# A change to a kernel

A Trainium2 kernel in raw Bass. Each change is traced through the code before it is run; then its result is given, and at the end why.

## The inputs

From the reference program:

~~~python
kernel_name = 'mk_vit_tower_cls_d1_tok_img256_r4_d1f86f'
~~~

The reference program's inputs, by name, type and shape:

~~~text
x: float32 [64, 64, 64, 1]
cls_tok: float32 [1, 1, 64]
L0_tok_p_w: float32 [3, 32]
L0_tok_p_b: float32 [32]
L0_tok_fw1: float32 [4, 32, 32, 12, 12, 2]
L0_tok_fw2: float32 [4, 32, 32, 12, 12, 2]
L0_tok_w_w: float32 [4, 32, 32]
L0_tok_w_b: float32 [4, 32]
L0_tok_bn_g: float32 [4, 32]
L0_tok_bn_b: float32 [4, 32]
L0_tok_q_w: float32 [32, 1]
L0_tok_q_b: float32 [1]
L0_attn_kln_weight: float32 [8, 1, 8]
L0_attn_kln_bias: float32 [8, 1, 8]
L0_attn_vln_weight: float32 [8, 1, 8]
L0_attn_vln_bias: float32 [8, 1, 8]
L0_ffn_router_w: float32 [8, 64]
L0_ffn_w1: float32 [8, 64, 64]
L0_ffn_b1: float32 [8, 64]
L0_ffn_w2: float32 [8, 64, 64]
L0_ffn_b2: float32 [8, 64]
~~~

## The kernel

This version passes the check below. Parts that the changes do not touch are left out, as marked.

~~~python
import numpy as np
import concourse.bass as bass
from concourse import mybir
from contextlib import ExitStack
BATCH, SIDE, CHANNELS, LAYERS = 64, 64, 32, 4
KX_HALF, KY = 12, 12
KX = 2 * KX_HALF
POSITIONS = SIDE * SIDE
QUAD = 4
QUADS = BATCH // QUAD
PAIRS = QUADS // 2
FEATURE_ROWS = 3
BN_EPS = 1e-5
HEADS, HEAD_DIM = 8, 8
DIM = HEADS * HEAD_DIM
EXPERTS = 8
TOKENS = SIDE + 1
LN_EPS = 1e-5
SLOTS = BATCH // 2 + 1
# ... lines 20 to 49 left out
def shape_tables():
# ... lines 51 to 55 left out
    ident = np.eye(128, dtype=np.float32)
# ... lines 57 to 59 left out
    heads = (head[:, None] == head[None, :]).astype(np.float32) / np.float32(TOKENS)
    heads = np.concatenate([heads, heads])
# ... lines 62 to 65 left out
def tower_kernel(nc, images, p_rows, p_cols, mode_w, conv_w, layer_cols, q_cols, cls_tok, head_rows,
# ... lines 67 to 70 left out
    AX = mybir.AxisListType
    raw_d = nc.dram_tensor("raw_maps", [LAYERS, QUADS, 128, POSITIONS], fp32, kind="Internal").ap()
    mixed_d = nc.dram_tensor("mixed_modes", [2 * KX, KY // 2, CHANNELS, 2 * BATCH], fp32, kind="Internal").ap()
    half_d = nc.dram_tensor("half_inverse", [KY * 2, 4, 16, BATCH * CHANNELS], fp32, kind="Internal").ap()
    tok_d = nc.dram_tensor("token_maps", [BATCH, 8, 512], fp32, kind="Internal").ap()
    ctx = ExitStack()
    with ctx:
        def sem(name):
# ... lines 79 to 92 stand in the diff
        at_part = take(2 * 48 * CHANNELS)
        at_w = take(2 * KX * 64)
        at_w2 = take(KX * 64)
        at_img = take(POSITIONS)
        at_half = take(2 * 2048)
        vin = [view(at_in + s * POSITIONS, POSITIONS) for s in range(2)]
        vmap = [view(at_map + s * POSITIONS, POSITIONS) for s in range(2)]
        modes = view(at_modes, KX * KY * BATCH).rearrange("p (y x b) -> p y x b", y=KY, x=KX)
        part = [view(at_part + s * 48 * CHANNELS, 48 * CHANNELS).rearrange("p (k c) -> p k c", c=CHANNELS)
# ... lines 102 to 120 left out
        ident, average, image_of = masks[:, 0:128], masks[:, 128:256], masks[:, 256:288]
        head_mask, falling = masks[:, 288:352], masks[:, 352:360]
# ... lines 123 to 136 left out
        qbias = view(take(1), 1)
        eps_col = view(take(1), 1)
        hrow = [view(at_map + s * 1024, 1024) for s in range(2)]
        tables_in = sem("tables_in")
        zeroed = sem("zeroed")
        grids_in = sem("grids_in")
        layer_in = sem("layer_in")
        t_ready = sem("t_ready")
        t_prod = sem("t_prod")
        e_copied = sems("e_copied")
        ld = [sems("ld_a"), sems("ld_b")]
        relu_done = sem("relu_done")
        transposed = sem("transposed")
        dft_full = sem("dft_full")
        part_a, part_v = sem("part_a"), sem("part_v")
        xs_full = sem("xs_full")
        modes_a, modes_v = sem("modes_a"), sem("modes_v")
        w_in = sems("w_in", 4)
        signed = sem("signed")
# ... lines 156 to 167 left out
        bn_v, bn_p, bn_s = sem("bn_v"), sem("bn_p"), sem("bn_s")
        bn_ready = sem("bn_ready")
        vchain = sem("vchain")
        proj_full, proj_ev, proj_st = sems("proj_full"), sems("proj_ev"), sems("proj_st")
        passed = sem("passed")
        from_one = [dft_full, xs_full, modes_a, modes_v, *out_ev, *stat_done, *map_st, *proj_ev, *proj_st]
        def past(n):
            return n + 1
        at_tail = at_small - 4 * SLOTS - 3 * SLOTS * HEADS
# ... lines 177 to 205 stand in the diff
        ln_sum, ln_root = sem("ln_sum"), sem("ln_root")
        n1_ready, kv_ready = sem("n1_ready"), sem("kv_ready")
# ... lines 208 to 223 stand in the diff
        def wait_full(eng, k):
# ... lines 225 to 352 stand in the diff
                    begin(k)
                    for c in range(0, n, 512):
                        w = min(512, n - c)
                        last = nc.tensor.matmul(ps[:, bank(k) + c // 512, 0:w], pick[0:24, 128 * p:128 * p + 128],
                                                combt[0:24, at + c:at + c + w], start=True, stop=True)
# ... lines 358 to 427 stand in the diff
            fall = falling.unsqueeze(1).broadcast_to([128, SLOTS, EXPERTS])
            logits = ps[:, bank(J_LOG), 0:SLOTS * EXPERTS]
            link(nc.vector.reduce_max(s1, e3(logits), AX.X))
            nc.vector.tensor_tensor(e3(g1), e3(logits), wide(s1), ALU.subtract).then_inc(job_ev[J_LOG % 2], 1)
            wait_evacuated(dve, J_LOG)
            dve.wait_ge(exp_out, 1)
            link(nc.vector.reduce_sum(s1, e3(g2), AX.X))
# ... lines 435 to 442 stand in the diff
            link(nc.vector.tensor_tensor(first, key, wide(s2), ALU.is_equal))
            link(nc.vector.scalar_tensor_tensor(out=other, in0=first, scalar=-2.0, in1=e3(g1), op0=ALU.mult,
                                                op1=ALU.add))
            link(nc.vector.reduce_max(s3, other, AX.X))
            link(nc.vector.tensor_tensor(flag, other, wide(s3), ALU.is_equal))
            link(nc.vector.tensor_tensor(key, flag, fall, ALU.mult))
            link(nc.vector.reduce_max(s2, key, AX.X))
# ... lines 450 to 454 left out
            link(nc.vector.reciprocal(s2, s4))
            link(nc.vector.tensor_tensor(flag, key, wide(s2), ALU.mult))
            def three(value, rest, half, outs):
                link(nc.vector.tensor_copy(half, value))
                link(nc.vector.tensor_copy(outs[0], half))
                link(nc.vector.tensor_tensor(rest, value, half, ALU.subtract))
                link(nc.vector.tensor_copy(half, rest))
# ... lines 462 to 470 stand in the diff
                    wait_full(dve, k)
# ... lines 472 to 481 stand in the diff
        def raw_half(l, q, h):
            if isinstance(l, int) and isinstance(q, int):
                return raw_d[l, q, :, 2048 * h:2048 * h + 2048]
            return raw_d[bass.ds(l, 1), bass.ds(q, 1), :, 2048 * h:2048 * h + 2048].rearrange("a b p n -> (a b p) n")
        def half(tile, h):
            return tile[:, 2048 * h:2048 * h + 2048]
        def y_step(l, q):
# ... lines 489 to 500 left out
        def _(sp):
            for s in from_one:
                sp.sem_inc(s, 1)
            for dst, src in ((img[0:BATCH, :], images), (fy.rearrange("p h n -> p (h n)"), fy_d), (fx, fx_d),
                             (ix[0:96, :], ix_d), (iy[0:96, :], iy_d), (masks, masks_d), (qcols, q_cols),
                             (pcol[0:32, :], p_cols), (p0, p_rows[0:1, :].broadcast_to([128, 32]))):
                sp.dma_start(dst, src).then_inc(tables_in, 16)
            sp.wait_ge(zeroed, 4)
            sp.dma_start(img[BATCH:BATCH + FEATURE_ROWS, :], grids_d).then_inc(grids_in, 16)
            sp.dma_start(prow[BATCH:BATCH + FEATURE_ROWS, :], p_rows[1:4, :]).then_inc(grids_in, 16)
            def layer_tables(l):
                for j in range(QUAD):
                    src = conv_w[l] if isinstance(l, int) else \
                        conv_w[bass.ds(l, 1), :, :].rearrange("a c o -> (a c) o")
                    sp.dma_start(wbd[32 * j:32 * j + 32, 32 * j:32 * j + 32], src).then_inc(layer_in, 16)
                src = layer_cols[l] if isinstance(l, int) else \
                    layer_cols[bass.ds(l, 1), :, :].rearrange("a p n -> (a p) n")
                sp.dma_start(lcols, src).then_inc(layer_in, 16)
            def weights(l, ky):
                src = mode_w[l, ky] if isinstance(l, int) else \
# ... lines 521 to 523 left out
            def mix(l):
# ... lines 525 to 540 left out
                sp.wait_ge(dft_full, past(2 * y_step(l, QUADS)))
                apart(sp)
                weights(l, 3)
                for p in range(KY // 2):
# ... lines 545 to 547 left out
                    for m in range(2):
                        for ri in range(2):
                            k = ri * KX + m * KX_HALF
                            sp.dma_start(mixed_d[k:k + KX_HALF, p, :, :].rearrange("k o n -> o k n"),
                                         view(at_map + POSITIONS + p % 2 * 1536, 1536)
                                         [64 * m + 32 * ri:64 * m + 32 * ri + 32]
                                         .rearrange("o (k n) -> o k n", n=2 * BATCH)).then_inc(mix_st[p % 2], 16)
# ... lines 555 to 564 left out
            def g_load(q, s):
                for x in range(4):
                    src = half_d[:, x, :, bass.ds(q * 128, 128)]
                    sp.dma_start(gtile[s][24 * x:24 * x + 24], src).then_inc(g_in[s], 16)
            def input_load(l, q, s, h):
                sp.dma_start(half(vin[s], h), raw_half(l - 1, q, h)).then_inc(ld[s][h], 16)
            def output_pass(l, first):
# ... lines 572 to 578 left out
                def steps(it, more):
                    for s in range(2):
                        q = 2 * it + s
                        for h in range(2):
                            if more:
                                sp.wait_ge(out_full[h], QUADS * l + q + 1)
# ... lines 585 to 590 left out
                            sp.wait_ge(out_ev[h], past(QUADS * l + q + 1))
# ... lines 592 to 595 left out
            def spectrum_pass(l):
                for s in range(2):
                    sp.wait_ge(map_st[s], past(32 * PAIRS * l))
# ... lines 599 to 608 left out
                sp.wait_ge(transposed, y_step(l, QUADS - 2) + 1)
# ... lines 610 to 612 left out
                sp.wait_ge(transposed, y_step(l, QUADS - 1) + 1)
# ... lines 614 to 620 left out
                spectrum_pass(l)
                layer_tables(l)
                mix(l)
                output_pass(l, False)
            for s in range(2):
                sp.wait_ge(map_st[s], past(32 * PAIRS * LAYERS))
# ... lines 627 to 646 stand in the diff
            def part_evac(l, q, s, c):
                for h in range(2):
                    act.wait_ge(dft_full, past(2 * c + h + 1))
                    if h == 0 and not isinstance(c, int):
                        act.wait_ge(xs_full, past(x_step(l, q) - 1))
                    for ri in range(2):
                        src = ps[0:64, 2 * h:2 * h + 2, 0:384].rearrange("p b (c n) -> p n b c", c=4)
# ... lines 654 to 657 left out
            def modes_evac(q, s, c):
                act.wait_ge(xs_full, past(c + 1))
                for j in range(2):
                    for ri in range(2):
                        src = ps[32 * j:32 * j + 32, 4 + 2 * s:6 + 2 * s, 0:288]\
                            .rearrange("p h (y r x) -> p h y r x", y=6, r=2)[:, :, :, ri, :]
                        dst = modes[32 * ri:32 * ri + 32, :, :, bass.ds(QUAD * q + j, 1)]\
# ... lines 665 to 688 left out
            def map_evac(l, it, s, h):
                act.wait_ge(out_full[h], QUADS * l + 2 * it + s + 1)
                if h == 0:
                    act.wait_ge(map_st[s], past(32 * (PAIRS * l + it)))
                    act.wait_ge(stat_done[s], past(PAIRS * l + it))
                nc.scalar.copy(half(vmap[s], h).rearrange("p (b n) -> p b n", b=4), ps[:, 4 * h:4 * h + 4, :])\
                    .then_inc(out_ev[h], 1)
            def norm_root(l):
                act.wait_ge(bn_p, 2 * l + 2)
                nc.scalar.activation(tiny[:, 3:4], ps[:, 1, 0:1], ACT.Sqrt, bias=eps_col).then_inc(bn_s, 1)
            act.wait_ge(zeroed, 5)
            part_evac(0, 0, 0, 0)
            act.wait_ge(xs_full, past(1))
            nc.scalar.copy(spect[:, 0:288], ps[:, 4, 0:288]).then_inc(modes_a, 1)
# ... lines 703 to 711 left out
            with act.Fori(1, LAYERS) as l:
                act.wait_ge(bn_ready, l)
# ... lines 714 to 740 left out
                        if not last or n < 4:
                            relu(2 * l - 1, it + n // 4, n % 4 // 2, n % 2)
                with act.Fori(0, PAIRS - 1) as it:
                    output(l, it, False)
                output(l, PAIRS - 1, True)
                norm_root(l)
# ... lines 747 to 758 stand in the diff
            def y_transform(l, q, s, c):
                pe.wait_ge(transposed, c + 1)
                blocks = vmap[s].rearrange("p (h d m) -> p h d m", h=2, d=16)
                for h in range(2):
                    if not isinstance(c, int):
                        pe.wait_ge(part_a, 2 * c + h - 1)
# ... lines 765 to 770 left out
            def x_transform(l, q, s, c, x):
                pe.wait_ge(part_a, 2 * c + 2)
                pe.wait_ge(part_v, 2 * c + 2)
                if not isinstance(x, int):
                    pe.wait_ge(modes_a, past(x - 1))
                    pe.wait_ge(modes_v, past(x - 1))
# ... lines 777 to 781 left out
            def mix(l):
                pe.wait_ge(modes_a, past(x_step(l, QUADS)))
                pe.wait_ge(modes_v, past(x_step(l, QUADS)))
                for what, n in MIX_ORDER:
# ... lines 786 to 797 left out
                    else:
                        pe.wait_ge(kx_in[n % 2], 32 * (RING // 2 * l + n // 2 + 1))
                        rows = kxin[n % 2][0:96].rearrange("k (o e b) -> k e b o", e=2, b=BATCH)
# ... lines 801 to 807 left out
            def map_out(l, it, s, stationary, source, ready):
                for h in range(2):
                    ready(h)
                    pe.wait_ge(out_ev[h], past(QUADS * l + 2 * it + s))
# ... lines 812 to 819 left out
                    if h == 0:
                        pe.wait_ge(g_in[s], 64 * (PAIRS * l + it + 1))
# ... lines 822 to 826 left out
            def norm_sums(l):
                for h in range(2):
                    pe.wait_ge(out_ev[h], past(QUADS * (l + 1)))
# ... lines 830 to 842 left out
            pe.wait_ge(modes_a, past(1))
            pe.wait_ge(modes_v, past(1))
            with pe.Fori(0, PAIRS) as it:
                for s in range(2):
                    pe.wait_ge(e_copied[s], it + 1)
                    pe.wait_ge(modes_a, past(2 * it + s))
# ... lines 849 to 892 left out
        def _(dve):
            links = [0]
            def link(ins):
                links[0] += 1
                ins.then_inc(vchain, 1)
                dve.wait_ge(vchain, links[0])
            def part_evac(l, q, s, c):
                for h in range(2):
# ... lines 901 to 903 left out
                    for ri in range(2):
                        src = ps[64:128, 2 * h:2 * h + 2, 0:384].rearrange("p b (c n) -> p n b c", c=4)
# ... lines 906 to 909 left out
            def modes_evac(q, s, c):
                dve.wait_ge(xs_full, past(c + 1))
                for j in range(2, 4):
                    for ri in range(2):
                        src = ps[32 * j:32 * j + 32, 4 + 2 * s:6 + 2 * s, 0:288]\
                            .rearrange("p h (y r x) -> p h y r x", y=6, r=2)[:, :, :, ri, :]
                        dst = modes[32 * ri:32 * ri + 32, :, :, bass.ds(QUAD * q + j, 1)]\
# ... lines 917 to 1064 left out
def laid_out(x, cls_tok, L0_tok_p_w, L0_tok_p_b, L0_tok_fw1, L0_tok_fw2, L0_tok_w_w, L0_tok_w_b, L0_tok_bn_g,
# ... lines 1066 to 1073 left out
    cols = np.stack([a(L0_tok_w_b), a(L0_tok_bn_g), a(L0_tok_bn_b)], axis=2)
# ... lines 1075 to 1101 left out
~~~

## The check

Each version is built for the chip and then run in the instruction-level simulator with its race detector on. The run must end, and the outputs must be finite and agree with the reference within bounds. A version can fail by a data race, a semaphore race, a deadlock, NaN or inf, wrong values, a read of memory that it has not written, or a refusal by the build. The simulator fills memory that was never written with NaN and refuses most reads of bytes that still belong to an earlier tile.

## Change 1, to the kernel above

~~~diff
--- before.py
+++ after.py
@@ -79,14 +79,21 @@
             return ctx.enter_context(nc.semaphore(name))
         def sems(name, n=2):
             return [sem(f"{name}{i}") for i in range(n)]
-        arena = ctx.enter_context(nc.sbuf_tensor("arena", [128, 53000], fp32))
+        with nc.sbuf_tensor("inputs", [128, 2 * POSITIONS], fp32) as inputs:
+            pass
+        PARTS_R = SLOTS * 128 + 2 * 512 + 2 * EXPERTS
+        parts_r = ctx.enter_context(nc.sbuf_tensor("parts_r", [128, PARTS_R], mybir.dt.float32r))
+        ctx.enter_context(nc.sbuf_tensor("rest_of_inputs", [128, 2 * POSITIONS - PARTS_R], fp32))
+        arena = ctx.enter_context(nc.sbuf_tensor("arena", [128, 53000 - 2 * POSITIONS], fp32))
         ps = ctx.enter_context(nc.psum_tensor("ps", [128, 8, 512], fp32))
         top = [0]
         def take(n):
             top[0] += n
             return top[0] - n
         def view(at, n):
-            return arena[:, at:at + n]
+            if at + n <= 2 * POSITIONS:
+                return inputs[:, at:at + n]
+            return arena[:, at - 2 * POSITIONS:at - 2 * POSITIONS + n]
         at_in = take(2 * POSITIONS)
         at_map = take(2 * POSITIONS)
         at_modes = take(KX * KY * BATCH)
@@ -177,29 +184,40 @@
         COLS = SLOTS * DIM
         MAPS = (BATCH // 2) * DIM
         TCOLS = SLOTS * 128
-        top[0] = 0
         tok = lambda n=COLS: view(take(n), n)
         as_slots = lambda t: t.rearrange("p (s d) -> p s d", d=DIM)
         as_heads = lambda t: t.rearrange("p (g d) -> p g d", d=HEAD_DIM)
-        h0, n1, dev, sq, kk, vk, hsum, h1, n2 = (tok() for _ in range(9))
+        bf16, fp32r = mybir.dt.bfloat16, mybir.dt.float32r
+        top[0] = at_map + 2048
+        h0, n1, dev, sq, kk, vk, hsum = (tok() for _ in range(7))
         n1t = view(take(TCOLS), TCOLS)
-        kvm = view(take(4096), 4096)
-        hid = [view(take(TCOLS), TCOLS) for _ in range(EXPERTS // 2)]
-        clsrow = hid[0][:, 0:4096]
+        hid = [n1t] + [view(take(TCOLS), TCOLS) for _ in range(EXPERTS // 2 - 1)]
         hrows = view(take(256), 256)
         router = view(take(EXPERTS), EXPERTS)
         w1 = view(take(512), 512)
         w2 = view(take(256), 256).rearrange("p (e d) -> p e d", d=DIM)
         b1 = view(take(4), 4)
         b2 = view(take(DIM), DIM)
-        clso = view(take(DIM), DIM)
-        bf16 = mybir.dt.bfloat16
         combt = view(take(TCOLS // 2), TCOLS // 2).bitcast(bf16)
         picks = view(take(512), 512)
         pick = view(take(256), 256).bitcast(bf16)
         b2p = [view(take(DIM // 2), DIM // 2).bitcast(bf16) for _ in range(3)]
         assert top[0] <= at_tail
-        comb3 = kk[:, 1320:2112].rearrange("p (s e) -> p s e", e=24)
+        h1, n2 = kk, vk
+        at_kk = at_map + 2048 + 4 * COLS
+        outt = view(at_kk, 2048 + 128)
+        top[0] = 0
+        def take_r(n):
+            at = take(n)
+            return parts_r[:, at:at + n]
+        n2r = take_r(TCOLS)
+        w1h, w1l, rth, rtl = take_r(512), take_r(512), take_r(EXPERTS), take_r(EXPERTS)
+        assert top[0] == PARTS_R
+        kvm = hid[1][:, 0:4096]
+        kvc = view(take(DIM), DIM)
+        clst = view(take(DIM), DIM)
+        assert top[0] <= at_map
+        comb3 = h0[:, 1320:2112].rearrange("p (s e) -> p s e", e=24)
         s1, s2, s3, s4 = (view(at_tail + SLOTS * i, SLOTS) for i in range(4))
         g1, g2, g3 = (view(at_tail + 4 * SLOTS + SLOTS * HEADS * i, SLOTS * HEADS) for i in range(3))
         tok_in = sem("tok_in")
@@ -208,16 +226,21 @@
         n2_ready = sem("n2_ready")
         job_full = sems("job_full")
         job_ev = sems("job_ev")
-        cls_in = sem("cls_in")
+        tok_st = sem("tok_st")
+        n2_high = sem("n2_high")
+        parted = sem("parted")
         exp_out = sem("exp_out")
         split_ready = sem("split_ready")
         out_ready = sem("out_ready")
         stored = sem("stored")
-        (J_N1T, J_N1T2, J_N1C, J_KV, J_KV2, J_CLS, J_CLS2, J_ATT, J_N2T, J_N2T2, J_N2C, J_LOG) = range(12)
-        J_UP = 12
-        J_CT = J_UP + 12
-        J_BC = J_CT + 3
+        (J_N1T, J_N1T2, J_N1C, J_KVC, J_KV, J_KV2, J_ATT, J_ATT2, J_CLS, J_CLST, J_N2T, J_N2T2, J_N2C, J_LOG,
+         J_UP) = range(15)
+        J_CT = J_UP + 9
+        J_BC = J_CT + 6
         J_OUT = J_BC + 12
+        def up_job(p, i):
+            return J_UP + 3 * p + i + (3 if p == 3 else 0)
+        QUARTER = BATCH // 8
         PARTS = ((0, 2048), (2048, 2048), (4096, 128))
         def bank(k):
             return 4 * (k % 2)
@@ -225,128 +248,166 @@
             eng.wait_ge(job_full[k % 2], k // 2 + 1)
         def wait_evacuated(eng, k):
             eng.wait_ge(job_ev[k % 2], k // 2 + 1)
-        def sync_tokens(sp):
-            for s in range(2):
-                sp.wait_ge(proj_st[s], past(64 * PAIRS))
-            sp.dma_start(as_slots(h0)[:, 0:BATCH // 2, :],
-                         tok_d.rearrange("(s e) r (u y) -> (e r u) s y", e=2, y=DIM)).then_inc(tok_in, 16)
+        def sync_constants(sp):
             sp.dma_start(as_slots(h0)[:, BATCH // 2, :], cls_tok.broadcast_to([128, DIM])).then_inc(tok_in, 16)
             sp.dma_start(hrows.rearrange("p (a d) -> p a d", a=4),
                          head_rows.unsqueeze(0).broadcast_to([128, 4, DIM])).then_inc(tok_in, 16)
-            sp.dma_start(router[0:64], router_t).then_inc(tok_in, 16)
-            sp.dma_start(w1[0:64].rearrange("p (e f) -> p e f", e=EXPERTS), w1_t).then_inc(tok_in, 16)
+            for i in range(2):
+                rows = slice(64 * i, 64 * i + 64)
+                sp.dma_start(router[rows], router_t).then_inc(tok_in, 16)
+                sp.dma_start(w1[rows].rearrange("p (e f) -> p e f", e=EXPERTS), w1_t).then_inc(tok_in, 16)
             sp.dma_start(w2, w2_rows).then_inc(tok_in, 16)
             sp.dma_start(b1, b1_cols).then_inc(tok_in, 16)
             sp.dma_start(picks[0:24], picks_d).then_inc(tok_in, 16)
             for i in range(3):
                 sp.dma_start(b2[8 * i:8 * i + 8], b2_rows).then_inc(tok_in, 16)
-            wait_evacuated(sp, J_CLS)
-            wait_evacuated(sp, J_CLS2)
-            for e in range(2):
-                sp.dma_start(clso[e:BATCH:2], clsrow[0:1, 2048 * e:2048 * e + 2048]
-                             .rearrange("a (b d) -> a b d", d=DIM)).then_inc(cls_in, 16)
-            sp.wait_ge(out_ready, 2)
+        def quarter_load(sp, c):
+            for s in range(2):
+                sp.wait_ge(proj_st[s], past(64 * 2 * (c + 1)))
+            sp.dma_start(as_slots(h0)[:, QUARTER * c:QUARTER * c + QUARTER, :],
+                         tok_d[16 * c:16 * c + 16].rearrange("(s e) r (u y) -> (e r u) s y", e=2, y=DIM))\
+              .then_inc(tok_st, 16)
+        def sync_tokens(sp):
             o = as_slots(dev)
-            for e in range(2):
-                sp.dma_start(out[e:BATCH:2, 1:TOKENS, :].rearrange("s t d -> t s d"),
-                             o[64 * e:64 * e + 64, 0:BATCH // 2, :]).then_inc(stored, 16)
+            for i in range(2):
+                sp.wait_ge(out_ready, i + 1)
+                for e in range(2):
+                    sp.dma_start(out[32 * i + e:32 * i + 32:2, 1:TOKENS, :].rearrange("s t d -> t s d"),
+                                 o[64 * e:64 * e + 64, 16 * i:16 * i + 16, :]).then_inc(stored, 16)
+            sp.wait_ge(out_ready, 3)
             sp.dma_start(out[:, 0, :], o[0:BATCH, BATCH // 2, :]).then_inc(stored, 16)
-            sp.wait_ge(stored, 48)
+            sp.wait_ge(stored, 80)
+        def spans(a, n):
+            return slice(a, a + n), slice(HEADS * a, HEADS * (a + n))
+        def first_roots(act, a, n, which):
+            step = 2 * (0 if a == BATCH // 2 else 1 + a // QUARTER) + which + 1
+            sl, hd = spans(a, n)
+            act.wait_ge(ln_sum, step)
+            if which == 0:
+                nc.scalar.activation(s3[:, sl], s2[:, sl], ACT.Sqrt, bias=eps_col, scale=1.0 / DIM)\
+                    .then_inc(ln_root, 1)
+            else:
+                nc.scalar.activation(g3[:, hd], g2[:, hd], ACT.Sqrt, bias=0.0, scale=1.0 / (HEAD_DIM - 1))\
+                    .then_inc(ln_root, 1)
         def scalar_tokens(act):
-            def root(k, dst, src, scale, bias):
-                act.wait_ge(ln_sum, k)
-                nc.scalar.activation(dst, src, ACT.Sqrt, bias=bias, scale=scale).then_inc(ln_root, 1)
             def evac(k, dst, rows, width):
                 wait_full(act, k)
                 src = ps[0:rows, bank(k):bank(k) + 4, :].rearrange("p b n -> p (b n)")[:, 0:width]
-                nc.scalar.copy(dst, src).then_inc(job_ev[k % 2], 1)
-            root(1, s3, s2, 1.0 / DIM, eps_col)
+                return nc.scalar.copy(dst, src)
+            def last_root(i, a, n):
+                act.wait_ge(ln_sum, 11 + i)
+                nc.scalar.activation(s3[:, a:a + n], s2[:, a:a + n], ACT.Sqrt, bias=eps_col, scale=1.0 / DIM)\
+                    .then_inc(ln_root, 1)
             for k, (at, n) in zip((J_N1T, J_N1T2, J_N1C), PARTS):
-                evac(k, n1t[0:64, at:at + n], 64, n)
-            root(2, g3, g2, 1.0 / (HEAD_DIM - 1), 0.0)
-            for k, at in ((J_CLS, 0), (J_CLS2, 2048)):
-                evac(k, clsrow[0:1, at:at + 2048], 1, 2048)
-            root(3, s3, s2, 1.0 / DIM, eps_col)
+                evac(k, n1t[0:64, at:at + n], 64, n).then_inc(job_ev[k % 2], 1)
+            last_root(0, 0, 16)
+            evac(J_CLS, clst[0:64], 64, BATCH).then_inc(job_ev[J_CLS % 2], 1)
+            last_root(1, 16, 17)
             for k, (at, n) in zip((J_N2T, J_N2T2, J_N2C), PARTS):
-                evac(k, n1t[0:64, at:at + n], 64, n)
+                evac(k, n2r[:, at:at + n], 128, n).then_inc(n2_high, 1)
             wait_evacuated(act, J_LOG)
             nc.scalar.activation(g2, g1, ACT.Exp).then_inc(exp_out, 1)
-            for p in range(EXPERTS // 2):
+            def gelu(p):
                 for i, (at, n) in enumerate(PARTS):
-                    k = J_UP + 3 * p + i
+                    k = up_job(p, i)
                     wait_full(act, k)
                     src = ps[:, bank(k):bank(k) + 4, :].rearrange("p b n -> p (b n)")[:, 0:n]
                     nc.scalar.activation(hid[p][:, at:at + n], src, ACT.Gelu, bias=b1[:, p:p + 1])\
                         .then_inc(job_ev[k % 2], 1)
+            for p in range(EXPERTS // 2 - 1):
+                gelu(p)
             for i, (at, n) in enumerate(PARTS):
-                evac(J_CT + i, combt[0:24, at:at + n], 24, n)
+                evac(J_CT + i, combt[0:24, at:at + n], 24, n).then_inc(job_ev[(J_CT + i) % 2], 1)
+            gelu(EXPERTS // 2 - 1)
+            evac(J_OUT, outt[:, 0:2048], 128, 2048).then_inc(job_ev[J_OUT % 2], 1)
+            evac(J_OUT + 1, outt[0:64, 2048:2176], 64, 128).then_inc(job_ev[(J_OUT + 1) % 2], 1)
         def tensor_tokens(pe):
             def begin(k):
                 pe.wait_ge(job_ev[k % 2], k // 2)
             def cols(k, rows, width):
                 return ps[rows, bank(k):bank(k) + 4, :].rearrange("p b n -> p (b n)")[:, 0:width]
-            def turn(k, tiles, source, rows=slice(0, 64)):
+            def turn(k, tiles, source, rows):
                 begin(k)
                 for i, t in enumerate(tiles):
                     last = nc.tensor.transpose(cols(k, rows, 2048)[:, 128 * i:128 * i + 128], source[:, t, :],
                                                ident)
                 last.then_inc(job_full[k % 2], 1)
             groups = (range(0, 16), range(16, 32), range(32, 33))
+            low, high = slice(0, 64), slice(64, 128)
             for s in range(2):
                 pe.wait_ge(proj_ev[s], past(PAIRS))
             pe.wait_ge(tok_in, 16 * 11)
-            pe.wait_ge(n1_ready, 1)
+            pe.wait_ge(n1_ready, 5)
             for k, tiles in zip((J_N1T, J_N1T2, J_N1C), groups):
-                turn(k, tiles, as_slots(n1))
-            pe.wait_ge(kv_ready, 1)
+                turn(k, tiles, as_slots(n1), low)
+            pe.wait_ge(kv_ready, 5)
             k3, v3 = as_slots(kk), as_slots(vk)
+            begin(J_KVC)
+            nc.tensor.matmul(cols(J_KVC, low, 64), k3[low, BATCH // 2, :], v3[low, BATCH // 2, :], start=True,
+                             stop=True).then_inc(job_full[J_KVC % 2], 1)
             for e, k in ((0, J_KV), (1, J_KV2)):
                 begin(k)
                 rows = slice(64 * e, 64 * e + 64)
                 for t in range(BATCH // 2):
-                    dst = cols(k, slice(0, 64), 2048)[:, 64 * t:64 * t + 64]
-                    nc.tensor.matmul(dst, k3[rows, t, :], v3[rows, t, :], start=True, stop=False)
-                    last = nc.tensor.matmul(dst, k3[rows, BATCH // 2, :], v3[rows, BATCH // 2, :],
-                                            start=False, stop=True)
+                    last = nc.tensor.matmul(cols(k, low, 2048)[:, 64 * t:64 * t + 64], k3[rows, t, :],
+                                            v3[rows, t, :], start=True, stop=True)
                 last.then_inc(job_full[k % 2], 1)
+            wait_evacuated(pe, J_KV)
             wait_evacuated(pe, J_KV2)
-            for k, at in ((J_CLS, 0), (J_CLS2, 2048)):
+            for k, tiles in ((J_ATT, groups[0]), (J_ATT2, groups[1])):
                 begin(k)
-                for c in range(4):
-                    last = nc.tensor.matmul(ps[0:1, bank(k) + c, :], n1t[0:64, 4096:4097],
-                                            kvm[0:64, at + 512 * c:at + 512 * c + 512], start=True, stop=True)
+                for i, t in enumerate(tiles):
+                    for e in range(2):
+                        last = nc.tensor.matmul(cols(k, slice(64 * e, 64 * e + 64), 2048)[:, 64 * i:64 * i + 64],
+                                                n1t[0:64, 128 * t + 64 * e:128 * t + 64 * e + 64],
+                                                kvm[0:64, 2048 * e + 64 * t:2048 * e + 64 * t + 64],
+                                                start=True, stop=True)
                 last.then_inc(job_full[k % 2], 1)
-            begin(J_ATT)
+            begin(J_CLS)
             for b in range(BATCH):
-                t, e = b // 2, b % 2
-                last = nc.tensor.matmul(cols(J_ATT, slice(64 * e, 64 * e + 64), 2048)[:, 64 * t:64 * t + 64],
-                                        n1t[0:64, 128 * t + 64 * e:128 * t + 64 * e + 64],
-                                        kvm[0:64, 2048 * e + 64 * t:2048 * e + 64 * t + 64], start=True, stop=True)
-            last.then_inc(job_full[J_ATT % 2], 1)
-            pe.wait_ge(n2_ready, 1)
-            for k, tiles in zip((J_N2T, J_N2T2, J_N2C), groups):
-                turn(k, tiles, as_slots(n2))
+                at = 2048 * (b % 2) + 64 * (b // 2)
+                last = nc.tensor.matmul(cols(J_CLS, low, 64)[:, b:b + 1], kvm[0:64, at:at + 64],
+                                        n1t[0:64, 4096:4097], start=True, stop=True)
+            last.then_inc(job_full[J_CLS % 2], 1)
+            wait_evacuated(pe, J_CLS)
+            begin(J_CLST)
+            nc.tensor.transpose(cols(J_CLST, low, 64), clst[0:64], ident[0:64, 0:64])\
+                .then_inc(job_full[J_CLST % 2], 1)
+            for i, (k, tiles) in enumerate(zip((J_N2T, J_N2T2, J_N2C), groups)):
+                pe.wait_ge(n2_ready, min(i, 1) + 1)
+                begin(k)
+                for j, t in enumerate(tiles):
+                    for rows in (low, high):
+                        last = nc.tensor.matmul(cols(k, rows, 2048)[:, 128 * j:128 * j + 128], as_slots(n2)[:, t, :],
+                                                ident, start=True, stop=True)
+                last.then_inc(job_full[k % 2], 1)
             wait_evacuated(pe, J_N2C)
             wait_evacuated(pe, J_N2T2)
+            pe.wait_ge(parted, 4)
             begin(J_LOG)
             for t in range(SLOTS):
-                last = nc.tensor.matmul(cols(J_LOG, slice(0, 128), 264)[:, 8 * t:8 * t + 8],
-                                        n1t[0:64, 128 * t:128 * t + 128], router[0:64, :], start=True, stop=True)
+                for i, part in enumerate((rth, rtl)):
+                    last = nc.tensor.matmul(cols(J_LOG, slice(0, 128), 264)[:, 8 * t:8 * t + 8],
+                                            n2r[:, 128 * t:128 * t + 128], part, start=(i == 0), stop=(i == 1))
             last.then_inc(job_full[J_LOG % 2], 1)
-            for p in range(EXPERTS // 2):
+            def up(p):
                 for i, (at, n) in enumerate(PARTS):
-                    k = J_UP + 3 * p + i
+                    k = up_job(p, i)
                     begin(k)
-                    for c in range(0, n, 512):
-                        w = min(512, n - c)
-                        last = nc.tensor.matmul(ps[:, bank(k) + c // 512, 0:w], w1[0:64, 128 * p:128 * p + 128],
-                                                n1t[0:64, at + c:at + c + w], start=True, stop=True)
+                    for j, part in enumerate((w1h, w1l)):
+                        for c in range(0, n, 512):
+                            w = min(512, n - c)
+                            last = nc.tensor.matmul(ps[:, bank(k) + c // 512, 0:w], part[:, 128 * p:128 * p + 128],
+                                                    n2r[:, at + c:at + c + w], start=(j == 0), stop=(j == 1))
                     last.then_inc(job_full[k % 2], 1)
+            for p in range(EXPERTS // 2 - 1):
+                up(p)
             pe.wait_ge(split_ready, 1)
             for i, tiles in enumerate(groups):
-                turn(J_CT + i, tiles, comb3, rows=slice(0, 24))
-            wait_evacuated(pe, J_CT + 1)
-            wait_evacuated(pe, J_CT + 2)
+                turn(J_CT + i, tiles, comb3, slice(0, 24))
+            up(EXPERTS // 2 - 1)
+            for i in range(3):
+                wait_evacuated(pe, J_CT + i)
             for p in range(EXPERTS // 2):
                 for i, (at, n) in enumerate(PARTS):
                     k = J_BC + 3 * p + i
@@ -358,70 +419,120 @@
                     last.then_inc(job_full[k % 2], 1)
             wait_evacuated(pe, J_BC + 11)
             wait_evacuated(pe, J_BC + 10)
-            for k, tiles in ((J_OUT, range(32)), (J_OUT + 1, range(32, 33))):
+            for k, width, parts in ((J_OUT, 512, PARTS[0:2]), (J_OUT + 1, 128, PARTS[2:3])):
                 begin(k)
-                for i, t in enumerate(tiles):
-                    dst = cols(k, slice(0, 128), 2048)[:, 64 * i:64 * i + 64]
-                    for p in range(EXPERTS // 2):
-                        nc.tensor.matmul(dst, hid[p][:, 128 * t:128 * t + 128], w2[:, p, :], start=(p == 0),
-                                         stop=False)
-                    for i3 in range(3):
-                        last = nc.tensor.matmul(dst, combt[0:24, 128 * t:128 * t + 128], b2p[i3][0:24, :],
-                                                start=False, stop=(i3 == 2))
+                steps = [(w2[:, p, :], hid[p][:]) for p in range(EXPERTS // 2)]
+                steps += [(b2p[i3][0:24, :], combt[0:24]) for i3 in range(3)]
+                for j, (weights, tokens) in enumerate(steps):
+                    for c in range(parts[0][1] // width):
+                        for i, (at, n) in enumerate(parts):
+                            last = nc.tensor.matmul(ps[64 * i:64 * i + 64, bank(k) + c, 0:width], weights,
+                                                    tokens[:, at + width * c:at + width * c + width],
+                                                    start=(j == 0), stop=(j == len(steps) - 1))
                 last.then_inc(job_full[k % 2], 1)
+            begin(J_OUT + 2)
+            for c in range(16):
+                last = nc.tensor.transpose(cols(J_OUT + 2, slice(0, 128), 2048)[:, 128 * c:128 * c + 128],
+                                           outt[:, 128 * c:128 * c + 128], ident)
+            last.then_inc(job_full[(J_OUT + 2) % 2], 1)
+            begin(J_OUT + 3)
+            nc.tensor.transpose(cols(J_OUT + 3, slice(0, 128), 64), outt[0:64, 2048:2176], ident[0:64, 0:64])\
+                .then_inc(job_full[(J_OUT + 3) % 2], 1)
+        def vector_first_norms(dve, link, a, n, k):
+            sl, hd = spans(a, n)
+            at = slice(DIM * a, DIM * (a + n))
+            x3, d3, q3 = (as_slots(t)[:, sl, :] for t in (h0, dev, sq))
+            wide = lambda t: t[:, sl].unsqueeze(2).broadcast_to([128, n, DIM])
+            link(nc.vector.reduce_sum(s1[:, sl], x3, AX.X))
+            link(nc.vector.tensor_scalar(s4[:, sl], s1[:, sl], 1.0 / DIM, None, ALU.mult))
+            link(nc.vector.tensor_tensor(d3, x3, wide(s4), ALU.subtract))
+            link(nc.vector.tensor_tensor(sq[:, at], dev[:, at], dev[:, at], ALU.mult))
+            nc.vector.reduce_sum(s2[:, sl], q3, AX.X).then_inc(ln_sum, 1)
+            dve.wait_ge(ln_root, k)
+            link(nc.vector.reciprocal(s4[:, sl], s3[:, sl]))
+            link(nc.vector.tensor_tensor(as_slots(n1)[:, sl, :], d3, wide(s4), ALU.mult))
+            nc.vector.tensor_tensor(hsum[:, at], h0[:, at], n1[:, at], ALU.add).then_inc(n1_ready, 1)
+            n3, d3, q3 = (as_heads(t)[:, hd, :] for t in (n1, dev, sq))
+            wide = lambda t: t[:, hd].unsqueeze(2).broadcast_to([128, n * HEADS, HEAD_DIM])
+            link(nc.vector.reduce_sum(g1[:, hd], n3, AX.X))
+            link(nc.vector.tensor_scalar(g2[:, hd], g1[:, hd], 1.0 / HEAD_DIM, None, ALU.mult))
+            link(nc.vector.tensor_tensor(d3, n3, wide(g2), ALU.subtract))
+            link(nc.vector.tensor_tensor(sq[:, at], dev[:, at], dev[:, at], ALU.mult))
+            nc.vector.reduce_sum(g2[:, hd], q3, AX.X).then_inc(ln_sum, 1)
+            dve.wait_ge(ln_root, k + 1)
+            link(nc.vector.tensor_scalar(g1[:, hd], g3[:, hd], LN_EPS, None, ALU.add))
+            link(nc.vector.reciprocal(g2[:, hd], g1[:, hd]))
+            link(nc.vector.tensor_tensor(q3, d3, wide(g2), ALU.mult))
+            row = lambda i: hrows[:, 64 * i:64 * i + 64].unsqueeze(1).broadcast_to([128, n, DIM])
+            k3, v3, q3 = (as_slots(t)[:, sl, :] for t in (kk, vk, sq))
+            link(nc.vector.tensor_tensor(k3, q3, row(0), ALU.mult))
+            nc.vector.tensor_tensor(v3, q3, row(2), ALU.mult)
+            link(nc.vector.tensor_tensor(k3, k3, row(1), ALU.add))
+            last = nc.vector.tensor_tensor(v3, v3, row(3), ALU.add)
+            if a == BATCH // 2:
+                link(last)
+                last = nc.vector.tensor_scalar(vk[:, MAPS:COLS], vk[:, MAPS:COLS], 1.0 / 64, None, ALU.mult)
+            last.then_inc(kv_ready, 1)
         def vector_chain(dve, links):
             def link(ins):
                 links[0] += 1
                 ins.then_inc(vchain, 1)
                 dve.wait_ge(vchain, links[0])
-            def layer_norm(src, dst, k):
-                x3, d3 = as_slots(src), as_slots(dev)
-                wide = lambda t: t.unsqueeze(2).broadcast_to([128, SLOTS, DIM])
-                link(nc.vector.reduce_sum(s1, x3, AX.X))
-                link(nc.vector.tensor_scalar(s4, s1, 1.0 / DIM, None, ALU.mult))
-                link(nc.vector.tensor_tensor(d3, x3, wide(s4), ALU.subtract))
-                link(nc.vector.tensor_tensor(sq, dev, dev, ALU.mult))
-                nc.vector.reduce_sum(s2, as_slots(sq), AX.X).then_inc(ln_sum, 1)
-                dve.wait_ge(ln_root, k)
-                link(nc.vector.reciprocal(s4, s3))
-                link(nc.vector.tensor_tensor(as_slots(dst), d3, wide(s4), ALU.mult))
             dve.wait_ge(tok_in, 16 * 11)
-            layer_norm(h0, n1, 1)
-            nc.vector.tensor_tensor(hsum, h0, n1, ALU.add).then_inc(n1_ready, 1)
-            n3, d3 = as_heads(n1), as_heads(dev)
-            wide = lambda t: t.unsqueeze(2).broadcast_to([128, SLOTS * HEADS, HEAD_DIM])
-            link(nc.vector.reduce_sum(g1, n3, AX.X))
-            link(nc.vector.tensor_scalar(g2, g1, 1.0 / HEAD_DIM, None, ALU.mult))
-            link(nc.vector.tensor_tensor(d3, n3, wide(g2), ALU.subtract))
-            link(nc.vector.tensor_tensor(sq, dev, dev, ALU.mult))
-            nc.vector.reduce_sum(g2, as_heads(sq), AX.X).then_inc(ln_sum, 1)
-            dve.wait_ge(ln_root, 2)
-            link(nc.vector.tensor_scalar(g1, g3, LN_EPS, None, ALU.add))
-            link(nc.vector.reciprocal(g2, g1))
-            link(nc.vector.tensor_tensor(as_heads(sq), d3, wide(g2), ALU.mult))
-            row = lambda i: hrows[:, 64 * i:64 * i + 64].unsqueeze(1).broadcast_to([128, SLOTS, DIM])
-            link(nc.vector.tensor_tensor(as_slots(kk), as_slots(sq), row(0), ALU.mult))
-            link(nc.vector.tensor_tensor(as_slots(kk), as_slots(kk), row(1), ALU.add))
-            link(nc.vector.tensor_tensor(as_slots(vk), as_slots(sq), row(2), ALU.mult))
-            link(nc.vector.tensor_tensor(as_slots(vk), as_slots(vk), row(3), ALU.add))
-            nc.vector.tensor_scalar(vk[:, MAPS:COLS], vk[:, MAPS:COLS], 1.0 / 64, None, ALU.mult)\
-                .then_inc(kv_ready, 1)
+            vector_first_norms(dve, link, BATCH // 2, 1, 1)
+            for c in range(4):
+                dve.wait_ge(tok_st, 16 * (c + 1))
+                vector_first_norms(dve, link, QUARTER * c, QUARTER, 3 + 2 * c)
+            for s in range(2):
+                dve.wait_ge(proj_full[s], PAIRS)
+                dve.wait_ge(proj_st[s], past(64 * PAIRS))
+            for whole, high, low in ((w1, w1h, w1l), (router, rth, rtl)):
+                nc.vector.tensor_copy(high, whole).then_inc(parted, 1)
+                dve.wait_ge(parted, 1 if whole is w1 else 3)
+                nc.vector.tensor_tensor(low, whole, high.bitcast(fp32), ALU.subtract).then_inc(parted, 1)
+            heads = lambda n: head_mask[0:64].unsqueeze(1).broadcast_to([64, n, DIM])
+            wait_full(dve, J_KVC)
+            link(nc.vector.tensor_tensor(kvc[0:64], ps[0:64, bank(J_KVC), 0:64], head_mask[0:64], ALU.mult))
+            dve.sem_inc(job_ev[J_KVC % 2], 1)
             for k, at in ((J_KV, 0), (J_KV2, 2048)):
                 wait_full(dve, k)
                 src = ps[0:64, bank(k):bank(k) + 4, :].rearrange("p b (i d) -> p (b i) d", d=DIM)
-                nc.vector.tensor_tensor(kvm[0:64, at:at + 2048].rearrange("p (i d) -> p i d", d=DIM), src,
-                                        head_mask[0:64].unsqueeze(1).broadcast_to([64, 32, DIM]), ALU.mult)\
+                dst = kvm[0:64, at:at + 2048].rearrange("p (i d) -> p i d", d=DIM)
+                link(nc.vector.tensor_tensor(dst, src, heads(32), ALU.mult))
+                nc.vector.tensor_tensor(dst, dst, kvc[0:64].unsqueeze(1).broadcast_to([64, 32, DIM]), ALU.add)\
                     .then_inc(job_ev[k % 2], 1)
-            wait_full(dve, J_ATT)
+            def last_norm(i, a, n):
+                x3, d3, q3 = (as_slots(t)[:, a:a + n, :] for t in (h1, dev, sq))
+                at = slice(DIM * a, DIM * (a + n))
+                wide = lambda t: t[:, a:a + n].unsqueeze(2).broadcast_to([128, n, DIM])
+                link(nc.vector.reduce_sum(s1[:, a:a + n], x3, AX.X))
+                link(nc.vector.tensor_scalar(s4[:, a:a + n], s1[:, a:a + n], 1.0 / DIM, None, ALU.mult))
+                link(nc.vector.tensor_tensor(d3, x3, wide(s4), ALU.subtract))
+                link(nc.vector.tensor_tensor(sq[:, at], dev[:, at], dev[:, at], ALU.mult))
+                nc.vector.reduce_sum(s2[:, a:a + n], q3, AX.X).then_inc(ln_sum, 1)
+                dve.wait_ge(ln_root, 11 + i)
+                link(nc.vector.reciprocal(s4[:, a:a + n], s3[:, a:a + n]))
+                nc.vector.tensor_tensor(as_slots(n2)[:, a:a + n, :], d3, wide(s4), ALU.mult).then_inc(n2_ready, 1)
+            def attended(k, at):
+                wait_full(dve, k)
+                nc.vector.tensor_tensor(h1[:, at:at + 1024], ps[:, bank(k):bank(k) + 2, :]
+                                        .rearrange("p b n -> p (b n)"), hsum[:, at:at + 1024], ALU.add)\
+                    .then_inc(job_ev[k % 2], 1)
+                wait_evacuated(dve, k)
+            attended(J_ATT, 0)
+            last_norm(0, 0, 16)
+            attended(J_ATT2, 1024)
             link(nc.vector.tensor_copy(h1[:, MAPS:COLS], hsum[:, MAPS:COLS]))
-            nc.vector.tensor_tensor(h1[:, 0:MAPS], ps[:, bank(J_ATT):bank(J_ATT) + 4, :]
-                                    .rearrange("p b n -> p (b n)"), hsum[:, 0:MAPS], ALU.add)\
-                .then_inc(job_ev[J_ATT % 2], 1)
-            wait_evacuated(dve, J_ATT)
-            dve.wait_ge(cls_in, 32)
-            link(nc.vector.tensor_tensor(h1[0:BATCH, MAPS:COLS], hsum[0:BATCH, MAPS:COLS], clso[0:BATCH], ALU.add))
-            layer_norm(h1, n2, 3)
-            nc.vector.tensor_tensor(hsum, h1, n2, ALU.add).then_inc(n2_ready, 1)
+            wait_full(dve, J_CLST)
+            nc.vector.tensor_tensor(h1[0:BATCH, MAPS:COLS], hsum[0:BATCH, MAPS:COLS], ps[0:64, bank(J_CLST), 0:64],
+                                    ALU.add).then_inc(job_ev[J_CLST % 2], 1)
+            wait_evacuated(dve, J_CLST)
+            last_norm(1, 16, 17)
+            for i, (k, (at, n)) in enumerate(zip((J_N2T, J_N2T2, J_N2C), PARTS)):
+                dve.wait_ge(n2_high, i + 1)
+                src = ps[64:128, bank(k):bank(k) + 4, :].rearrange("p b n -> p (b n)")[:, 0:n]
+                nc.vector.tensor_tensor(n2r[64:128, at:at + n], src, n2r[64:128, at:at + n].bitcast(fp32),
+                                        ALU.subtract).then_inc(job_ev[k % 2], 1)
             wait_full(dve, J_LOG)
             e3 = lambda t: t.rearrange("p (s e) -> p s e", e=EXPERTS)
             wide = lambda t: t.unsqueeze(2).broadcast_to([128, SLOTS, EXPERTS])
@@ -435,8 +546,8 @@
             link(nc.vector.reciprocal(s2, s1))
             link(nc.vector.tensor_tensor(e3(g1), e3(g2), wide(s2), ALU.mult))
             link(nc.vector.reduce_max(s1, e3(g1), AX.X))
-            first, other, key = e3(kk[:, 0:264]), e3(kk[:, 264:528]), e3(kk[:, 528:792])
-            second, flag = e3(kk[:, 792:1056]), e3(kk[:, 1056:1320])
+            first, other, key = e3(h0[:, 0:264]), e3(h0[:, 264:528]), e3(h0[:, 528:792])
+            second, flag = e3(h0[:, 792:1056]), e3(h0[:, 1056:1320])
             link(nc.vector.tensor_tensor(flag, e3(g1), wide(s1), ALU.is_equal))
             link(nc.vector.tensor_tensor(key, flag, fall, ALU.mult))
             link(nc.vector.reduce_max(s2, key, AX.X))
@@ -462,9 +573,10 @@
                 link(nc.vector.tensor_copy(outs[1], half))
                 link(nc.vector.tensor_tensor(rest, rest, half, ALU.subtract))
                 link(nc.vector.tensor_copy(outs[2], rest))
-            three(flag, key, e3(vk[:, 0:132].bitcast(bf16)), [comb3[:, :, 8 * i:8 * i + 8] for i in range(3)])
-            three(b2[0:24], vk[0:24, 132:196], vk[0:24, 196:228].bitcast(bf16), [t[0:24] for t in b2p])
+            three(flag, key, e3(n1[:, 0:132].bitcast(bf16)), [comb3[:, :, 8 * i:8 * i + 8] for i in range(3)])
+            three(b2[0:24], n1[0:24, 132:196], n1[0:24, 196:228].bitcast(bf16), [t[0:24] for t in b2p])
             nc.vector.tensor_copy(pick[0:24], picks[0:24]).then_inc(split_ready, 1)
+            nc.vector.tensor_tensor(hsum, h1, n2, ALU.add).then_inc(n2_ready, 1)
             for p in range(EXPERTS // 2):
                 for i, (at, n) in enumerate(PARTS):
                     k = J_BC + 3 * p + i
@@ -472,10 +584,16 @@
                     src = ps[:, bank(k):bank(k) + 4, :].rearrange("p b n -> p (b n)")[:, 0:n]
                     nc.vector.tensor_tensor(hid[p][:, at:at + n], hid[p][:, at:at + n], src, ALU.mult)\
                         .then_inc(job_ev[k % 2], 1)
-            for k, (at, n) in ((J_OUT, (0, MAPS)), (J_OUT + 1, (MAPS, DIM))):
-                wait_full(dve, k)
-                src = ps[:, bank(k):bank(k) + 4, :].rearrange("p b n -> p (b n)")[:, 0:n]
-                nc.vector.tensor_tensor(dev[:, at:at + n], src, hsum[:, at:at + n], ALU.add).then_inc(out_ready, 1)
+            dve.wait_ge(n2_ready, 3)
+            wait_full(dve, J_OUT + 2)
+            turned = ps[:, bank(J_OUT + 2):bank(J_OUT + 2) + 4, :].rearrange("p b (t h d) -> p h (b t) d", h=2, d=DIM)
+            for i in range(2):
+                here = slice(1024 * i, 1024 * i + 1024)
+                nc.vector.tensor_tensor(as_slots(dev[:, here]), turned[:, i], as_slots(hsum[:, here]), ALU.add)\
+                    .then_inc(out_ready, 1)
+            wait_full(dve, J_OUT + 3)
+            nc.vector.tensor_tensor(dev[:, MAPS:COLS], ps[:, bank(J_OUT + 3), 0:64], hsum[:, MAPS:COLS], ALU.add)\
+                .then_inc(out_ready, 1)
         block = ctx.enter_context(nc.Block())
         def apart(eng):
             eng.sem_inc(passed, 1)
@@ -627,20 +745,21 @@
             for s in range(2):
                 for h in range(2):
                     input_load(LAYERS, s, s, h)
-            def project(it, more):
-                for s in range(2):
-                    if more:
-                        sp.wait_ge(proj_full[s], it + 1)
-                        for h in range(2):
-                            input_load(LAYERS, 2 * it + s + 2, s, h)
-                    sp.wait_ge(proj_ev[s], past(it + 1))
-                    for c in range(4):
-                        dst = tok_d[bass.ds((2 * it + s) * QUAD, QUAD), c:c + 5:4, :]
-                        sp.dma_start(dst, hrow[s][32 * c:32 * c + QUAD].rearrange("j (r n) -> j r n", r=2))\
-                          .then_inc(proj_st[s], 16)
-            with sp.Fori(0, PAIRS - 1) as it:
-                project(it, True)
-            project(PAIRS - 1, False)
+            sync_constants(sp)
+            for q in range(QUADS):
+                s, it = q % 2, q // 2
+                if q + 2 < QUADS:
+                    sp.wait_ge(proj_full[s], it + 1)
+                    for h in range(2):
+                        input_load(LAYERS, q + 2, s, h)
+                sp.wait_ge(proj_ev[s], past(it + 1))
+                for c in range(4):
+                    dst = tok_d[QUAD * q:QUAD * q + QUAD, c:c + 5:4, :]
+                    sp.dma_start(dst, hrow[s][32 * c:32 * c + QUAD].rearrange("j (r n) -> j r n", r=2))\
+                      .then_inc(proj_st[s], 16)
+                if q % 4 == 0 and q:
+                    quarter_load(sp, q // 4 - 1)
+            quarter_load(sp, 3)
             sync_tokens(sp)
         @block.scalar
         def _(act):
@@ -747,12 +866,19 @@
             act.wait_ge(bn_v, 3 * LAYERS + 2)
             for s in range(2):
                 act.wait_ge(map_st[s], past(32 * PAIRS * LAYERS))
-            with act.Fori(0, PAIRS) as it:
-                for s in range(2):
-                    act.wait_ge(proj_full[s], it + 1)
-                    act.wait_ge(proj_st[s], past(64 * it))
-                    nc.scalar.activation(hrow[s].rearrange("p (r n) -> p r n", r=2), ps[:, 2 * s:2 * s + 2, :],
-                                         ACT.Identity, bias=qbias).then_inc(proj_ev[s], 1)
+            for q in range(QUADS):
+                s, it = q % 2, q // 2
+                act.wait_ge(proj_full[s], it + 1)
+                act.wait_ge(proj_st[s], past(64 * it))
+                nc.scalar.activation(hrow[s].rearrange("p (r n) -> p r n", r=2), ps[:, 2 * s:2 * s + 2, :],
+                                     ACT.Identity, bias=qbias).then_inc(proj_ev[s], 1)
+                if q == 1:
+                    first_roots(act, BATCH // 2, 1, 0)
+                    first_roots(act, BATCH // 2, 1, 1)
+                if q >= 4 and q % 2:
+                    first_roots(act, QUARTER * (q // 4 - 1), QUARTER, q // 2 % 2)
+            for k in range(2):
+                first_roots(act, QUARTER * 3, QUARTER, k)
             scalar_tokens(act)
         @block.tensor
         def _(pe):
~~~

### Trace

1. The hunks, in order.
   - Memory: `inputs` is allocated and left, then `parts_r` (float32r) and `rest_of_inputs` take its place. `arena` shrinks by `2 * POSITIONS`, and `view` picks a tensor.
   - Tail layout: h0 to hsum move to `at_map + 2048`. `n1t` becomes `hid[0]`, `kvm` becomes `hid[1]`, h1/n2 alias kk/vk, and `comb3` moves into h0.
   - Semaphores: `cls_in` goes; `tok_st`, `n2_high` and `parted` come. Jobs are renumbered.
   - SP: `sync_tokens` splits into `sync_constants`, `quarter_load` and the stores.
   - ACT: roots by quarter, new evacuations, a reordered last gelu.
   - PE: KVC, ATT2, a column-wise CLS, n2 duplicated on 128 partitions, float32r logits and up, and a transposed output.
   - DVE: norms by quarter, splits into high and low parts, new scratch, and an output through `turned`.
   - Projection: the SP and ACT loops are unrolled, with quarter work inside.

2. Space. `PARTS_R` = 33*128 + 1024 + 16 = 5264 words; the rest is 8192 - 5264 = 2928. With an arena of 53000 - 8192 the total stays 53000 words. `kvc` and `clst` start at 5264 and end at 5392, below `at_map` = 8192, so both lie in `inputs`. `vin` covers words 0 to 8191, the bytes of `parts_r`, if the allocator reuses the freed range. No growth results.

3. Can DVE write `w1h` while a projection still reads `vin`? Before the split stands `dve.wait_ge(proj_full[s], PAIRS)` for both s, eight matmul groups each. All sixteen projections have then read their inputs, and every input load came before them. That closes it.

4. Job numbers. N1T..N1C = 0..2, KVC 3, KV 4, 5, ATT 6, 7, CLS 8, CLST 9, N2 10..12, LOG 13, UP 14. `up_job` gives 14..22 for p = 0..2 and 14+9+3 = 26..28 for p = 3. `J_CT` = 23..25, `J_BC` = 29..40, `J_OUT` = 41. No number is used twice. ACT evacuates 14..22, then 23..25, then 26..28, the order in which PE issues them. `begin(43)` needs `job_ev[1]` >= 21: odd jobs 1..41 are 21. `begin(44)` needs `job_ev[0]` >= 22: even jobs 0..42 are 22. Both are reachable.

5. Does sharing `proj_st[0]` let quarter 0 pass early? At q = 4 SP has already issued stores for q = 0, 2 and 4 (192), and waits for 128 + 1. The q = 4 stores follow `sp.wait_ge(proj_ev[0], past(3))`, and that evacuation follows `act.wait_ge(proj_st[s], past(64 * it))` with it = 2, that is 129. So all of q = 0 and 2 landed before q = 4's stores were issued. For `proj_st[1]` only q = 1 and 3 are issued. At q = 8 and 12 the same chain holds with 256 and 384, and the last load waits for all 512. Ordered.

6. Can `tok_st` >= 16 be met by parts of two quarter loads? Load 1 is issued at q = 8 after its `proj_ev`. ACT reaches q = 8 only after q = 5, where `first_roots(act, 0, 8, 0)` waits for `ln_sum` 3. DVE raises that only after `dve.wait_ge(tok_st, 16)`. Load 2 lies behind q = 9 (`ln_sum` 5), and load 3 behind q = 13 (`ln_sum` 7). Each load starts after the wait for the one before.

7. Root counts. The class slot gives `ln_sum` 1, 2. Quarters give 3..10, and the last norms 11, 12. ACT's steps at q = 1, 5, 7, 9, 11, 13, 15 and after are 1, 2, then 3..10. No cycle: quarter 0 needs stores through q = 3 only.

8. The constants' semaphore. `tok_in` is raised by `cls_tok` (1), `hrows` (2), the loop `for i in range(2):` with `router[rows]` and `w1[rows]` (3 to 6), `w2` (7), `b1` (8), `picks` (9), and three `b2` rows (10 to 12). The total is 12 * 16 = 192. The old list had the h0 map load, `cls_tok`, `hrows`, one router, one w1, `w2`, `b1`, `picks`, three `b2`: 11. One load moved to `tok_st` and two were added. The waits are unchanged: `pe.wait_ge(tok_in, 16 * 11)` and `dve.wait_ge(tok_in, 16 * 11)`, both 176.

9. Does anything order the twelve DMAs before those waits? `sync_constants` issues all twelve with no wait among them. The Trainium skill's DMA page says that completion is not FIFO per issuing engine and that data has landed only at the full count. 176 of 192 can be reached with any one of the twelve missing, or with several partly landed. So which increments satisfy the wait is not fixed.

10. Does a later wait cover the missing one? No printed line waits for `tok_in` at 192. SP's later waits are on `proj_full`, `proj_ev`, `proj_st`, `out_ready` and `stored`. DVE reads the class slot of h0 and `hrows` right after 176, PE and DVE read `w1`, `router`, `w2` and `b2` later. A late load would be an unordered read too, but the wait itself is met first.

11. Remaining places. `v3` mult is unlinked, yet the linked `k3` add follows it on DVE before `v3` is read; the Trainium skill calls that queue strict FIFO, so the wait on the `k3` add's increment covers the `v3` mult too. `parted` runs 1, 2, 3, 4 from DVE alone, with waits at 1, 3 and 4. `n2r` rows 64 to 127 are written by ACT, then rewritten by DVE after `n2_high`, and PE waits for both evacuations. The `n2_ready` count 3 comes from DVE itself. `kvm` in `hid[1]` is last read by J_CLS, which precedes gelu 1.

12. Operands. DVE reads one PSUM input per instruction, and PE writes fp32 to PSUM. The float32r parts are produced by `tensor_copy`, subtraction and a ScalarE copy. The printed lines give no certain refusal.

13. Weighing. The quarter pipeline and job numbers hold. The count in steps 8 to 10 does not: two waits at 176 stand against twelve unordered increments of 16. It holds on every schedule as an ambiguous wait, and the resulting data race on a constant is secondary. The forecast is a semaphore race on `tok_in`.

Verdict before the run: it fails with a semaphore race (chance of passing: 9 in 100).

### Result

The version failed with a data race.

~~~text
RaceCondition: Single-core race (core 0)
WRITE(arena) without proper synchronization with prior op READ(arena) which is DVE instruction #1177, but this WRITE is only synchronized with DVE instructions through #1168. The current op is SDMA packets on HWDGE queue of SP (qSPDynamicHW) engines 0,1,2,3,4,5,6,7,8,9,10,11,12,13,14,15 (#851 on engine 0).
Prior Instruction I-4871 : DVE BNStats out=[dt.float32@arena_set:R[DVE_tmp_4882][[44808, 128], [1, 6]]] in=[dt.float32@arena_set+4096:[[44808, 128], [1, 512]]] 
Current Instruction I-818 :  SP DMACopy out=[dt.float32@arena_set+4096:[[44808, 128], [1, 64]]] in=[dt.float32@in_cls_tok_set:[[0, 128], [1, 64]]] queue=qSPDynamicHW mode=Copy oob_is_err=True cce_op=AluOpType.bypass single_packet=False ant_dge_precooked=True  update:S[tok_in]+=16
~~~

## Trying a fix

The message sets SP's `cls_tok` DMA (I-818), a write of 64 words at arena+4096, against DVE's BNStats #1177 reading 512 words there. The DMA is ordered only after DVE #1168. `arena` now starts at `at_map`, so `vmap[1]` starts at 4096; h0 starts at 2048 and its slot 32 lies 2048 further, also 4096. Change 1 moved h0 there and issues `sync_constants` before the projections. SP has waited for `map_st`, which covers the stores of the maps, not their statistics. Formerly `proj_st` brought ACT's `bn_v` wait along. SP needs that wait before its first constant; it also covers the quarter loads into `vmap[0]`. The final `stat_done` count would rest on left-out lines. Steps 8 to 10 name a second fault: twelve `tok_in` loads, waits for eleven.

~~~diff
--- before.py
+++ after.py
@@ -337,5 +337,5 @@
             for s in range(2):
                 pe.wait_ge(proj_ev[s], past(PAIRS))
-            pe.wait_ge(tok_in, 16 * 11)
+            pe.wait_ge(tok_in, 16 * 12)
             pe.wait_ge(n1_ready, 5)
             for k, tiles in zip((J_N1T, J_N1T2, J_N1C), groups):
@@ -479,5 +479,5 @@
                 ins.then_inc(vchain, 1)
                 dve.wait_ge(vchain, links[0])
-            dve.wait_ge(tok_in, 16 * 11)
+            dve.wait_ge(tok_in, 16 * 12)
             vector_first_norms(dve, link, BATCH // 2, 1, 1)
             for c in range(4):
@@ -746,4 +746,5 @@
                 for h in range(2):
                     input_load(LAYERS, s, s, h)
+            sp.wait_ge(bn_v, 3 * LAYERS + 2)
             sync_constants(sp)
             for q in range(QUADS):
~~~

ACT already waits for `bn_v` at `3 * LAYERS + 2` before its first projection, so the count is reachable; the last normalisation likely follows every BNStats in DVE order. SP has issued the first input loads by then, so no cycle is seen. Both `tok_in` waits now need all 192. The remaining risk is a left-out projection operand under the constants or the early norms, or a later fault in the rewritten tail. Chance of passing: 71 in 100.

The patched version passed the check.

The run confirms that the patched version passes the check; it was not run on a chip, and none of the three hunks was tested alone. The `bn_v` wait cures the fault. It gives up some overlap: constants outside `vmap` and the input load for q = 2 now wait too. The load for q = 3 and the quarter loads into `vmap[0]` needed no new wait: each already followed a `proj_ev` wait of SP, and ACT raises `proj_ev` only after its own `bn_v` wait. Issuing only the `cls_tok` load behind the new wait would hold less; that was not run. That the count follows every BNStats was a guess at left-out lines, marked as likely.

## Why change 1 failed

The rule is in the code and the message: a DMA may overwrite bytes only after their last reader has finished. Before the change h0 lay at word 0, outside `vmap`, and its loads stood in `sync_tokens` behind `proj_st`. The second rule is the DMA page's: only the full count shows that every load has landed.

The fault could show on a chip: the Trainium skill's overview says that engines run unsynchronised except through semaphores, so the DMA could corrupt the batch statistics.

The trace in hindsight. Step 3 asked about early overwriting only for `parts_r` over `vin`, and step 2 only added up space. No step asked who last read the words under the new h0. Step 9 noted that `sync_constants` has no wait among its DMAs, but followed only the `tok_in` count.

Printed code showed the danger. `map_evac` waits for both `map_st[s]` and `stat_done[s]` before rewriting `vmap[s]`, so the stores and the statistics are separate readers. SP's last printed wait before the constants is `sp.wait_ge(map_st[s], past(32 * PAIRS * LAYERS))`, and no printed line of SP waits for `stat_done`.

Steps 8 to 10 recount correctly: twelve DMAs give 192, against waits of 176. That second fault is real by the code and by the page that step 9 cites. What it alone would report was not run. The patched version waits for `16 * 12` in both places and does not have it. Step 13 forecast a semaphore race from it; the run reported a data race instead, on the write of `cls_tok`, which needs neither wait to be met.

To carry over. When a change moves a buffer over older storage and issues its loads earlier, list every reader and writer of the old bytes, engines as well as DMAs, and find the wait in the issuing queue that covers each, directly or through another engine's wait. When loads are added, recount every wait on their semaphore.
